# A change to a kernel

A Trainium2 kernel in raw Bass. Each change is traced through the code before it is run; then its result is given, and at the end why.

## The inputs

The reference program's inputs, by name, type and shape:

~~~text
x: float32 [6250, 96]
src: int32 [200000]
dst: int32 [200000]
edge_attr_32: float32 [200000, 32]
L0_gnn_W: float32 [96, 96]
L0_gnn_att_src: float32 [4, 24]
L0_gnn_att_dst: float32 [4, 24]
L0_gnn_gat_bias: float32 [96]
L0_gnn_proj_W: float32 [96, 96]
L0_gnn_proj_b: float32 [96]
L0_gnn_ln_g: float32 [96]
L0_gnn_ln_b: float32 [96]
L1_gnn_W1_msg: float32 [96, 96]
L1_gnn_W1_edge: float32 [32, 96]
L1_gnn_W1_root: float32 [96, 96]
L1_gnn_b1: float32 [96]
L1_gnn_W2_msg: float32 [96, 96]
L1_gnn_W2_edge: float32 [32, 96]
L1_gnn_W2_root: float32 [96, 96]
L1_gnn_b2: float32 [96]
L2_gnn_W1_l: float32 [96, 96]
L2_gnn_b1: float32 [96]
L2_gnn_W1_r: float32 [96, 96]
L2_gnn_W2_l: float32 [96, 96]
L2_gnn_b2: float32 [96]
L2_gnn_W2_r: float32 [96, 96]
L3_gnn_W1: float32 [96, 96]
L3_gnn_b1: float32 [96]
L3_gnn_W2: float32 [96, 96]
L3_gnn_b2: float32 [96]
L3_gnn_W3: float32 [96, 96]
L3_gnn_b3: float32 [96]
~~~

## The kernel

This version passes the check below. Parts that the changes do not touch are left out, as marked.

~~~python
from contextlib import ExitStack
import concourse.bass as bass
from concourse import mybir
P = 128
NODES = 6250
EDGES = 200000
DIM = 96
HEADS = 4
HDIM = DIM // HEADS
EDGE_DIM = 32
NB = -(-NODES // P)
NPAD = NB * P
LAST = NODES - (NB - 1) * P
GB = 7
NG = NB // GB
S = 8
T = -(-EDGES // (P * 2 * S)) * 2 * S
EPAD = P * T
ITERS = T // (2 * S)
HB = 16
HI = 64
HW = HDIM + 1
SW = HEADS * HW
W0 = SW + HEADS
BIG = 1e30
OUT_COLS = 256
F32 = mybir.dt.float32
I32 = mybir.dt.int32
BF16 = mybir.dt.bfloat16
ALU = mybir.AluOpType
ACT = mybir.ActivationFunctionType
AX = mybir.AxisListType
ATT, PROJ, MAX1, MAX2, MEAN1, MEAN2, GCN1, GCN2, GCN3 = range(9)
PHASE_COLS = [W0 + HEADS, DIM] + [2 * DIM] * 4 + [DIM] * 3
PASS_OF_PHASE = {ATT: 0, MAX1: 1, MAX2: 2, MEAN1: 3, MEAN2: 4, GCN1: 5, GCN2: 6, GCN3: 7}
MAX_PASSES = (1, 2)
def out_group_base(phase, kind):
    n = 0
    for f in range(9):
        if f == phase and kind == "rows":
            return n
        n += NG
        if f in PASS_OF_PHASE:
            if f == phase:
                return n
            n += NG
stage_base = out_group_base
def build(nc, x, src, dst, dst_before, edge_attr, att_W, att_src, att_dst, gat_bias, proj_WT, proj_b, ln_g, ln_b,
# ... lines 49 to 51 left out
    def sb(name, shape, dt=F32, stack=ctx):
        return stack.enter_context(nc.sbuf_tensor(name, shape, dt))
    def sem(name):
        return ctx.enter_context(nc.semaphore(name))
    table0 = nc.dram_tensor("table0", (NPAD, W0), F32, kind="Internal").ap()
    table = nc.dram_tensor("table", (NPAD, DIM), F32, kind="Internal").ap()
    hist0 = nc.dram_tensor("hist0", (EPAD, W0), F32, kind="Internal").ap()
    hist = nc.dram_tensor("hist", (EPAD, DIM), F32, kind="Internal").ap()
    ad_nodes = nc.dram_tensor("ad_nodes", (NPAD, HEADS), F32, kind="Internal").ap()
    ad_starts = nc.dram_tensor("ad_starts", (EPAD, HEADS), F32, kind="Internal").ap()
    last_row = nc.dram_tensor("last_row", (HI * P,), F32, kind="Internal").ap()
    start_row = nc.dram_tensor("start_row", (HI * P,), F32, kind="Internal").ap()
    X = sb("X", [P, NB, DIM])
    C = sb("C", [P, NB, DIM])
    TB = sb("TB", [P, NB * W0])
    TB0 = TB[:, :].rearrange("p (b w) -> p b w", w=W0)
    TBW = TB[:, 0:NB * DIM].rearrange("p (b w) -> p b w", w=DIM)
    EG = sb("EG", [P, NB * W0])
    EG0 = EG[:, :].rearrange("p (b w) -> p b w", w=W0)
    EGW = EG[:, 0:NB * DIM].rearrange("p (b w) -> p b w", w=DIM)
    ARENA = sb("ARENA", [P, T * HEADS])
    AD = ARENA[:, :].rearrange("p (t h) -> p t h", h=HEADS)
    ROWB = ARENA[:, 0:NPAD]
    R = ARENA[:, 0:NB * DIM].rearrange("p (b w) -> p b w", w=DIM)
    CQ = ARENA[:, 0:NB * W0].rearrange("p (b w) -> p b w", w=W0)
    SEL = sb("SEL", [P, NPAD])
    SRC = sb("SRC", [P, T], I32)
    same = sb("same", [P, T])
    reset = sb("reset", [P, T])
    G = sb("G", [P, 2, S * W0])
    H = sb("H", [P, 2, S * W0])
    G0 = G[:, :, :].rearrange("p s (k w) -> p s k w", w=W0)
    H0 = H[:, :, :].rearrange("p s (k w) -> p s k w", w=W0)
    GW = G[:, :, 0:S * DIM].rearrange("p s (k w) -> p s k w", w=DIM)
    HWD = H[:, :, 0:S * DIM].rearrange("p s (k w) -> p s k w", w=DIM)
    EA = sb("EA", [EDGE_DIM, 2, S, P])
    idx = sb("idx", [P, 2, S], I32)
    Zs = sb("Zs", [P, S, HEADS])
    Rm = sb("Rm", [P, S + 1, HEADS])
    EX = sb("EX", [P, 2, S, HEADS])
    U = sb("U", [P, SW])
    WR = sb("WR", [DIM, 9, 2 * DIM])
    WE = sb("WE", [EDGE_DIM, 2, DIM])
# ... lines 95 to 98 left out
    XT = sb("XT", [DIM, GB * P])
    STG = sb("STG", [P, GB * P])
# ... lines 101 to 108 left out
    whole = sb("whole", [P, 1])
# ... lines 110 to 123 left out
    rcnt = sb("rcnt", [P, NB])
    dis = sb("dis", [P, NB])
    nf = sb("nf", [P, NB])
    last_i = sb("last_i", [P, NB], I32)
    start_i = sb("start_i", [P, NB], I32)
    ADN = sb("ADN", [P, NB, HEADS])
    zself = sb("zself", [P, NB, HEADS])
    mx = sb("mx", [P, NB, HEADS])
    E3 = sb("E3", [P, 3, NB, HEADS])
    rden = sb("rden", [P, NB, HEADS])
    stat = sb("stat", [P, 2, NB])
    dst0 = sb("dst0", [P, 1], I32)
    F0 = sb("F0", [P, W0 + SW])
    QT = sb("QT", [SW, 4, P])
    Q = sb("Q", [P, W0])
    DST = C[:, :, :].rearrange("p b d -> p (b d)")[:, 0:T].bitcast(I32)
    PREV = C[:, :, :].rearrange("p b d -> p (b d)")[:, T:2 * T].bitcast(I32)
    HILO = C[:, :, :].rearrange("p b d -> p (b d)")[:, 2 * T:3 * T].bitcast(BF16)
    HIB, LOB = HILO[:, 0:T], HILO[:, T:2 * T]
    TMPI = EG[:, 0:T].bitcast(I32)
    OH = EG[:, T:T + HB * (HI + P)].bitcast(BF16)
    OHHI = OH[:, 0:2 * HB * HI].rearrange("p (s k m) -> p s k m", s=2, k=HB)
    OHLO = OH[:, 2 * HB * HI:2 * HB * (HI + P)].rearrange("p (s k m) -> p s k m", s=2, k=HB)
    psX = ctx.enter_context(nc.psum_tensor("psX", [P, 1024], F32))
    psO = ctx.enter_context(nc.psum_tensor("psO", [P, 2048], F32))
    psA = ctx.enter_context(nc.psum_tensor("psA", [P, 512], F32))
    psB = ctx.enter_context(nc.psum_tensor("psB", [P, 512], F32))
    OUTG = psO[:, 0:GB * OUT_COLS].rearrange("p (j c) -> p j c", c=OUT_COLS)
    ETERM = psO[:, :].rearrange("p (s b c) -> p s b c", s=2, b=2)
    psM = [psA, psB]
    inputs_loaded = sem("inputs_loaded")
    pads_zeroed = sem("pads_zeroed")
    consts_made = sem("consts_made")
    filled = sem("filled")
    weights_made = sem("weights_made")
    rows_ready = sem("rows_ready")
    staged = sem("staged")
    transposed = sem("transposed")
    xt_copied = sem("xt_copied")
    out_ready = sem("out_ready")
    out_used = sem("out_used")
    table_made = sem("table_made")
# ... lines 166 to 168 left out
    small_ready = sem("small_ready")
# ... lines 170 to 179 left out
    ad_scattered = sem("ad_scattered")
    ad_loaded = sem("ad_loaded")
    ad_first = sem("ad_first")
    gathered_of = [[sem(f"gathered{s}_passes{c}") for s in range(2)] for c in range(0, 8, 4)]
    idx_ready = [sem("idx_ready0"), sem("idx_ready1")]
    block_done = [sem("block_done0"), sem("block_done1")]
    hist_stored = [sem("hist_stored0"), sem("hist_stored1")]
    ea_loaded = [sem("ea_loaded0"), sem("ea_loaded1")]
# ... lines 188 to 193 left out
    end_free = sem("end_free")
    turn = {e: sem(f"turn_{e}") for e in ("pe", "act", "dve", "pool")}
# ... lines 196 to 198 left out
    N_INPUTS = 0
    block = ctx.enter_context(nc.Block())
    vec_rows = [proj_b, ln_g, ln_b, m1_b, m2_b, s1_b, s2_b, g1_b, g2_b, g3_b]
    PB, LG, LB, B_M1, B_M2, B_S1, B_S2, B_G1, B_G2, B_G3 = range(10)
# ... lines 203 to 218 left out
    ALL_LOADED = 16 * len(input_loads)
    @block.gpsimd
    def _(pool):
        nc.gpsimd.memset(ident[:, :], 0.0).then_inc(turn["pool"], 1)
        nc.gpsimd.memset(upper[:, :], 1.0).then_inc(turn["pool"], 1)
        pool.wait_ge(turn["pool"], 2)
        nc.gpsimd.affine_select(out=ident[:, :], in_=ident[:, :], compare_op=ALU.not_equal, fill=1.0, base=0,
                                pattern=[[-1, P]], channel_multiplier=1).then_inc(consts_made, 1)
        nc.gpsimd.affine_select(out=upper[:, :], in_=upper[:, :], compare_op=ALU.is_gt, fill=0.0, base=0,
                                pattern=[[1, HI]], channel_multiplier=-1).then_inc(consts_made, 1)
        nc.gpsimd.iota(iota_i[:, :], pattern=[[1, P]], base=0, channel_multiplier=0).then_inc(consts_made, 1)
        nc.gpsimd.iota(bound_i[:, :], pattern=[[0, 1]], base=T, channel_multiplier=T).then_inc(consts_made, 1)
        pool.wait_ge(node_idx, 1)
        pool.wait_ge(ad_made, 1)
        pool.wait_ge(starts_zeroed, 16)
        for b in range(NB):
            pool.indirect_dma_start(out=ad_starts, out_offset=bass.IndirectOffsetOnAxis(ap=start_i[:, b:b + 1], axis=0),
                                    in_=ADN[:, b, :], in_offset=None,
                                    bounds_check=EPAD - 1, oob_is_err=False).then_inc(ad_scattered, 16)
        pool.wait_ge(ad_stored, 16)
        pool.wait_ge(ad_loaded, 16)
        pool.indirect_dma_start(out=AD[:, 0, :], out_offset=None, in_=ad_nodes,
                                in_offset=bass.IndirectOffsetOnAxis(ap=dst0[:, 0:1], axis=0)).then_inc(ad_first, 16)
        for q in range(8):
            tab = table0 if q == 0 else table
            rec = hist0 if q == 0 else hist
            width = W0 if q == 0 else DIM
            pool.wait_ge(table_stored, 16 * NG * (q + 1))
            with pool.Fori(0, ITERS) as i:
                for s in range(2):
                    pool.wait_ge(idx_ready[s], i + (q * ITERS + 1))
                    pool.sem_inc(turn["pool"], 1)
                    pool.wait_ge(block_done[s], i + (q * ITERS + 1))
                    pool.sem_inc(turn["pool"], 1)
                    for k in range(S):
                        pool.indirect_dma_start(
                            out=G[:, s, k * width:(k + 1) * width], out_offset=None, in_=tab,
                            in_offset=bass.IndirectOffsetOnAxis(ap=idx[:, s, k:k + 1], axis=0)).then_inc(
                                gathered_of[q // 4][s], 16)
            pool.wait_ge(hist_stored[0], 32 + 16 * ITERS * (q + 1))
            pool.wait_ge(hist_stored[1], 32 + 16 * ITERS * (q + 1))
            pool.wait_ge(end_free, q + 1)
            for b in range(NB):
                pool.indirect_dma_start(
                    out=EG[:, b * width:(b + 1) * width], out_offset=None, in_=rec,
                    in_offset=bass.IndirectOffsetOnAxis(ap=last_i[:, b:b + 1], axis=0)).then_inc(end_gathered, 16)
    @block.sync
    def _(sp):
        sp.wait_ge(pads_zeroed, 1)
        for a, b in input_loads:
# ... lines 269 to 278 left out
        def store_table(q):
            tab = (table0 if q == 0 else table).rearrange("(b p) w -> p b w", p=P)
            tv = TB0 if q == 0 else TBW
            with sp.Fori(0, NG) as g:
                sp.wait_ge(table_made, g + (q * NG + 1))
                sp.dma_start(tab[:, bass.ds(g * GB, GB), :], tv[:, bass.ds(g * GB, GB), :]).then_inc(table_stored, 16)
        def edge_pass(q):
            rec = hv0 if q == 0 else hv
            width = W0 if q == 0 else DIM
            if q in MAX_PASSES:
                for s in range(2):
                    if q == MAX_PASSES[1]:
                        sp.wait_ge(eterm_ready[s], ITERS)
                    sp.dma_start(EA[:, s, :, :], ea[:, s * S:(s + 1) * S, :]).then_inc(ea_loaded[s], 16)
            def store(i, s):
                sp.wait_ge(block_done[s], i + (q * ITERS + 2))
                sp.dma_start(rec[:, bass.ds(i * (2 * S * width) + s * S * width, S * width)],
                             H[:, s, 0:S * width]).then_inc(hist_stored[s], 16)
            if q in MAX_PASSES:
                n0 = MAX_PASSES.index(q) * ITERS
                with sp.Fori(0, ITERS - 1) as i:
                    for s in range(2):
                        store(i, s)
                        sp.wait_ge(eterm_ready[s], i + (n0 + 1))
                        sp.dma_start(EA[:, s, :, :], ea[:, bass.ds(i * (2 * S) + (s * S + 2 * S), S), :]).then_inc(ea_loaded[s], 16)
                for s in range(2):
                    sp.wait_ge(block_done[s], (q + 1) * ITERS + 1)
                    sp.dma_start(rec[:, (T - 2 * S + s * S) * width:(T - 2 * S + s * S + S) * width],
                                 H[:, s, 0:S * width]).then_inc(hist_stored[s], 16)
            else:
                with sp.Fori(0, ITERS) as i:
                    for s in range(2):
                        store(i, s)
# ... lines 312 to 317 left out
        sp.wait_ge(ends_stored, 32)
        sp.dma_start(ROWB, last_row[0:NPAD].partition_broadcast(P)).then_inc(rowb_loaded, 16)
        sp.wait_ge(rowb_used, 1)
        sp.dma_start(ROWB, start_row[0:NPAD].partition_broadcast(P)).then_inc(rowb_loaded, 16)
        sp.wait_ge(rowb_used, 2)
        sp.wait_ge(ad_scattered, 16 * NB)
        sp.dma_start(ARENA[:, :], ad_starts.rearrange("(p t) h -> p (t h)", p=P)).then_inc(ad_loaded, 16)
        for q in range(8):
            if q > 0:
                store_table(q)
            edge_pass(q)
        sp.wait_ge(rows_ready, 9)
        sp.dma_start(out[0:(NB - 1) * P, :].rearrange("(b p) d -> p b d", p=P), X[:, 0:NB - 1, :]).then_inc(out_stored, 16)
        sp.dma_start(out[(NB - 1) * P:NODES, :], X[0:LAST, NB - 1, :]).then_inc(out_stored, 16)
        sp.wait_ge(out_stored, 32)
    @block.tensor
    def _(pe):
        def node_phase(f):
            cols = PHASE_COLS[f]
            base = out_group_base(f, "rows")
            with pe.Fori(0, NG) as g:
                pe.wait_ge(staged, g + (stage_base(f, "rows") + 1))
                pe.sem_inc(turn["pe"], 1)
                for j in range(GB):
                    mm = pe.transpose(psX[0:DIM, j * P:(j + 1) * P], STG[:, j * DIM:(j + 1) * DIM], ident[:, :])
                mm.then_inc(transposed, 1)
                pe.wait_ge(xt_copied, g + (f * NG + 1))
                pe.sem_inc(turn["pe"], 1)
                pe.wait_ge(out_used, g + (base + 1))
                pe.sem_inc(turn["pe"], 1)
                for j in range(GB):
                    mm = pe.matmul(OUTG[:, j, 0:cols], XT[:, j * P:(j + 1) * P], WR[:, f, 0:cols], start=True, stop=True)
                mm.then_inc(out_ready, 1)
        def edge_terms(q):
            n0 = MAX_PASSES.index(q) * ITERS
            pe.wait_ge(out_used, out_group_base({1: MAX1, 2: MAX2}[q], "carry") + 1)
            with pe.Fori(0, ITERS) as i:
                for s in range(2):
                    pe.wait_ge(ea_loaded[s], i * 16 + 16 * (n0 + 1))
                    pe.sem_inc(turn["pe"], 1)
                    pe.wait_ge(block_done[s], i + (q * ITERS + 1))
                    pe.sem_inc(turn["pe"], 1)
                    for k in range(S):
                        mm = pe.matmul(ETERM[:, s, k // 4, (k % 4) * DIM:(k % 4 + 1) * DIM], EA[:, s, k, :],
                                       WE[:, n0 // ITERS, :], start=True, stop=True)
                    mm.then_inc(eterm_ready[s], 1)
        small = [0]
        def carries(f, q):
            def wait_small():
                small[0] += 1
                pe.wait_ge(small_ready, small[0])
            wait_small()
            if q == 0:
                pe.transpose(psA[0:SW, 0:P], F0[:, 0:SW], ident[:, :])
                pe.transpose(psA[0:SW, P:2 * P], F0[:, W0:W0 + SW], ident[:, :]).then_inc(small_done, 1)
                wait_small()
                pe.transpose(psB[:, 0:SW], QT[:, 2, :], ident[0:SW, 0:SW])
                pe.transpose(psB[:, P:P + SW], QT[:, 0, :], ident[0:SW, 0:SW]).then_inc(small_done, 1)
            else:
                pe.transpose(psA[0:DIM, 0:P], HWD[:, 1, S - 1, :], ident[:, :]).then_inc(small_done, 1)
                wait_small()
                pe.transpose(psB[:, 0:DIM], QT[0:DIM, 0, :], ident[0:DIM, 0:DIM]).then_inc(small_done, 1)
            wait_small()
            width = W0 if q == 0 else DIM
            base = out_group_base(f, "carry")
            with pe.Fori(0, NG) as g:
                pe.wait_ge(out_used, g + (base + 1))
                pe.sem_inc(turn["pe"], 1)
                pe.wait_ge(staged, g + (stage_base(f, "carry") + 1))
                pe.sem_inc(turn["pe"], 1)
                for j in range(GB):
                    mm = pe.matmul(OUTG[:, j, 0:width], STG[:, j * P:(j + 1) * P], Q[:, 0:width],
                                   start=True, stop=True)
                mm.then_inc(out_ready, 1)
        pe.wait_ge(consts_made, 4)
        pe.wait_ge(weights_made, 1)
        node_phase(ATT)
        with pe.Fori(0, T // (2 * HB)) as i:
            for s in range(2):
                pe.wait_ge(onehots[s], i + 1)
                for k in range(HB):
                    mm = pe.matmul(psM[s][0:HI, 0:P], OHHI[:, s, k, :], OHLO[:, s, k, :], start=(k == 0), stop=(k == HB - 1))
                mm.then_inc(counted[s], 1)
        small[0] += 1
        pe.wait_ge(small_ready, small[0])
# ... lines 403 to 412 left out
        for b in range(NB):
            mm = pe.matmul(psB[:, b:b + 1], SEL[:, b * P:(b + 1) * P], ones[:, 0:1], start=True, stop=True)
        mm.then_inc(small_done, 1)
        carries(ATT, 0)
        node_phase(PROJ)
        for f in (MAX1, MAX2, MEAN1, MEAN2, GCN1, GCN2, GCN3):
            q = PASS_OF_PHASE[f]
            node_phase(f)
            if q in MAX_PASSES:
                edge_terms(q)
            carries(f, q)
    @block.scalar
    def _(act):
        def node_phase(f):
            rowsrc = X if f in (ATT, MAX1, MEAN1, GCN1) else C
            if f > 0:
                act.wait_ge(rows_ready, f)
            act.wait_ge(out_ready, stage_base(f, "rows")) if f > 0 else None
            act.sem_inc(turn["act"], 1)
            with act.Fori(0, NG) as g:
                nc.scalar.copy(STG[:, 0:GB * DIM].rearrange("p (j d) -> p j d", d=DIM),
                               rowsrc[:, bass.ds(g * GB, GB), :]).then_inc(staged, 1)
                act.wait_ge(transposed, g + (f * NG + 1))
                if f == PROJ:
                    nc.scalar.activation(XT[:, :], psX[0:DIM, 0:GB * P], ACT.Identity, bias=gbT[:, 0:1]).then_inc(xt_copied, 1)
                else:
                    nc.scalar.copy(XT[:, :], psX[0:DIM, 0:GB * P]).then_inc(xt_copied, 1)
        def edge_pass(q):
            with act.Fori(0, ITERS - 1) as i:
                for s in range(2):
                    if q == 0:
                        act.wait_ge(exp_in, i * 2 + (s + 1))
                        nc.scalar.activation(EX[:, :, :, :], EX[:, :, :, :], ACT.Exp).then_inc(exp_done, 1)
                    act.wait_ge(gathered_of[q // 4][s], i * (16 * S) + 16 * S * (q % 4 * ITERS + 1))
                    act.sem_inc(turn["act"], 1)
                    nc.scalar.copy(idx[:, s, :], SRC[:, bass.ds(i * (2 * S) + (2 * S + s * S), S)]).then_inc(idx_ready[s], 1)
            for s in range(2):
                if q == 0:
                    act.wait_ge(exp_in, 2 * (ITERS - 1) + s + 1)
                    nc.scalar.activation(EX[:, :, :, :], EX[:, :, :, :], ACT.Exp).then_inc(exp_done, 1)
                if q < 7:
                    act.wait_ge(gathered_of[q // 4][s], 16 * S * ITERS * (q % 4 + 1))
                    nc.scalar.copy(idx[:, s, :], SRC[:, s * S:(s + 1) * S]).then_inc(idx_ready[s], 1)
        def carries(f):
            with act.Fori(0, NG) as g:
                act.wait_ge(out_ready, g + stage_base(f, "carry"))
                act.sem_inc(turn["act"], 1)
                nc.scalar.copy(STG[:, :], SEL[:, bass.ds(g * (GB * P), GB * P)]).then_inc(staged, 1)
        exps = [2 * ITERS]
        def exp(ap):
            exps[0] += 1
            act.wait_ge(exp_in, exps[0])
            nc.scalar.activation(ap, ap, ACT.Exp).then_inc(exp_done, 1)
        roots = [0]
        def root(ap):
            roots[0] += 1
            act.wait_ge(sqrt_in, roots[0])
            nc.scalar.activation(ap, ap, ACT.Sqrt).then_inc(sqrt_done, 1)
# ... lines 471 to 482 left out
        root(stat[:, 1, :])
        for f in (MAX1, MAX2, MEAN1, MEAN2, GCN1, GCN2, GCN3):
            node_phase(f)
            edge_pass(PASS_OF_PHASE[f])
            carries(f)
            if f in (MAX2, MEAN2, GCN3):
                root(stat[:, 1, :])
    @block.vector
    def _(dve):
        steps = [0, 0]
        def link(ins):
            steps[0] += 1
            ins.then_inc(dve_step, 1)
            dve.wait_ge(dve_step, steps[1] + steps[0])
        def per(v, n, w):
            return v.unsqueeze(2).broadcast_to([P, n, w])
        def row(j, n):
            return rows[:, j:j + 1, :].broadcast_to([P, n, DIM])
        tt = nc.vector.tensor_tensor
        ts = nc.vector.tensor_scalar
        stt = nc.vector.scalar_tensor_tensor
        nc.vector.memset(X[96:P, NB - 1, :], 0.0).then_inc(pads_zeroed, 1)
        link(nc.vector.memset(H[:, :, :], 0.0))
        nc.vector.memset(zero64[:, :], 0.0).then_inc(filled, 1)
        link(nc.vector.memset(ones[:, :], 1.0))
        link(nc.vector.memset(onesrow[:, :], 0.0))
        link(nc.vector.memset(onesrow[:, HDIM:SW:HW], 1.0))
        link(nc.vector.memset(Rm[:, :, :], 0.0))
        link(nc.vector.memset(deg[:, :], 0.0))
        nc.vector.memset(SEL[:, :], 0.0).then_inc(zero_ready, 1)
        dve.wait_ge(consts_made, 4)
        link(nc.vector.tensor_copy(iota_b[:, :], iota_i[:, :]))
        link(nc.vector.tensor_copy(bound[:, 0:1], bound_i[:, :]))
        link(ts(bound[:, 1:2], bound[:, 0:1], float(T), None, ALU.add))
        dve.wait_ge(inputs_loaded, ALL_LOADED)
        link(nc.vector.memset(WR[:, ATT, HDIM:SW:HW], 0.0))
        for j, a in enumerate((0, 1)):
# ... lines 520 to 525 left out
        dve.sem_inc(out_used, 1)
        dve.sem_inc(block_done[0], 1)
        dve.sem_inc(block_done[1], 1)
        link(nc.vector.tensor_copy(dst0[:, :], DST[:, 0:1]))
        link(tt(same[:, :], DST, PREV, ALU.is_equal))
        link(nc.vector.tensor_reduce(whole[:, :], same[:, :], AX.X, ALU.min))
        link(ts(wdiag[:, :], ident[:, :], whole[:, 0:1], None, ALU.mult))
        link(nc.vector.memset(same[:, 0:1], 0.0))
        link(ts(reset[:, :], same[:, :], -1.0, BIG, ALU.add, ALU.mult))
        link(ts(TMPI, DST, 7, None, ALU.logical_shift_right))
        link(nc.vector.tensor_copy(HIB, TMPI))
# ... lines 537 to 568 left out
        base = steps[0]
# ... lines 570 to 582 left out
        steps[0] = base + 4 * (T // (2 * HB))
        steps[1] = 0
        link(nc.vector.tensor_tensor_scan(out=ends[:, :], data0=zero64[:, :], data1=deg[:, :], initial=0.0,
                                          op0=ALU.add, op1=ALU.add))
# ... lines 587 to 627 left out
        small = [4, 4]
        def small_sent():
            small[0] += 1
            dve.sem_inc(small_ready, 1)
        def small_got():
            small[1] += 1
            dve.wait_ge(small_done, small[1])
# ... lines 635 to 638 left out
        def prev_state(view, s, k, w):
            return view[:, s, k - 1, 0:w] if k else view[:, 1 - s, S - 1, 0:w]
        def attention_pass():
            base = steps[0]
            with dve.Fori(0, ITERS) as i:
                for s in range(2):
                    here = bass.ds(i * (2 * S) + s * S, S)
                    steps[1] = i * (2 * ATT_LINKS)
                    dve.wait_ge(gathered_of[0][s], i * (16 * S) + 16 * S)
                    dve.sem_inc(turn["dve"], 1)
                    link(tt(Zs[:, :, :], G0[:, s, :, SW:W0], AD[:, here, :], ALU.add))
                    link(stt(Zs[:, :, :], Zs[:, :, :], 0.2, Zs[:, :, :], ALU.mult, ALU.max))
# ... lines 651 to 673 left out
        ATT_LINKS = 2 + HEADS + 3 + 2 + 1 + 2 * S
        def running_pass(q):
            base = steps[0]
            biggest = q in MAX_PASSES
            mask, op0, op1 = (reset, ALU.add, ALU.max) if biggest else (same, ALU.mult, ALU.add)
            links = S + (2 if biggest else 0)
            with dve.Fori(0, ITERS) as i:
                for s in range(2):
                    steps[1] = i * (2 * links)
                    dve.wait_ge(gathered_of[q // 4][s], i * (16 * S) + 16 * S * (q % 4 * ITERS + 1))
                    dve.sem_inc(turn["dve"], 1)
                    if biggest:
                        dve.wait_ge(eterm_ready[s], i + (MAX_PASSES.index(q) * ITERS + 1))
                        for h in range(2):
                            ks = slice(4 * h, 4 * h + 4)
                            link(tt(GW[:, s, ks, :], GW[:, s, ks, :],
                                    ETERM[:, s, h, 0:4 * DIM].rearrange("p (k w) -> p k w", w=DIM), ALU.add))
                    dve.wait_ge(hist_stored[s], i * 16 + 16 * (q * ITERS + 2))
                    dve.sem_inc(turn["dve"], 1)
                    for k in range(S):
                        link(stt(HWD[:, s, k, :], prev_state(HWD, s, k, DIM), mask[:, bass.ds(i * (2 * S) + (s * S + k), 1)],
                                 GW[:, s, k, :], op0, op1))
                    dve.sem_inc(block_done[s], 1)
                assert steps[0] - base == 2 * links
            steps[0] = base + 2 * links * ITERS
            steps[1] = 0
# ... lines 700 to 753 left out
            steps[1] = 0
            if q in MAX_PASSES:
                link(tt(EGW, EGW, per(valid[:, :], NB, DIM), ALU.mult))
        def layernorm(V, tmp):
            link(nc.vector.reduce_sum(stat[:, 0, :], V, AX.X))
            link(ts(stat[:, 0, :], stat[:, 0, :], 1.0 / DIM, None, ALU.mult))
            link(tt(V, V, per(stat[:, 0, :], NB, DIM), ALU.subtract))
            link(tt(tmp, V, V, ALU.mult))
            link(nc.vector.reduce_sum(stat[:, 1, :], tmp, AX.X))
            link(ts(stat[:, 1, :], stat[:, 1, :], 1.0 / DIM, 1e-5, ALU.mult, ALU.add))
            roots[0] += 1
            dve.sem_inc(sqrt_in, 1)
            dve.wait_ge(sqrt_done, roots[0])
            link(nc.vector.reciprocal(stat[:, 1, :], stat[:, 1, :]))
            link(tt(V, V, per(stat[:, 1, :], NB, DIM), ALU.mult))
        def next_x():
            link(tt(X[:, :, :], X[:, :, :], EGW, ALU.add))
            layernorm(X[:, :, :], EGW)
            dve.sem_inc(rows_ready, 1)
# ... lines 773 to 803 left out
        for f in (MAX1, MAX2, MEAN1, MEAN2, GCN1, GCN2, GCN3):
            q = PASS_OF_PHASE[f]
            node_rows(f)
            dve.sem_inc(end_free, 1)
            running_pass(q)
            carries(f, q)
            if f in (MAX1, MAX2):
                link(tt(EGW, EGW, R, ALU.add))
                act_out = C[:, :, :] if f == MAX1 else EGW
                link(stt(act_out, EGW, 0.01, EGW, ALU.mult, ALU.max))
            elif f in (MEAN1, MEAN2):
                link(tt(EGW, EGW, per(rcnt[:, :], NB, DIM), ALU.mult))
                link(tt(EGW, EGW, R, ALU.add))
                if f == MEAN1:
                    link(ts(C[:, :, :], EGW, 0.0, None, ALU.max))
            else:
                link(tt(EGW, EGW, TBW, ALU.add))
                link(tt(EGW, EGW, per(dis[:, :], NB, DIM), ALU.mult))
                link(tt(EGW, EGW, row({GCN1: B_G1, GCN2: B_G2, GCN3: B_G3}[f], NB), ALU.add))
                if f != GCN3:
                    link(ts(C[:, :, :], EGW, 0.0, None, ALU.max))
            if f in (MAX2, MEAN2, GCN3):
                next_x()
            else:
                dve.sem_inc(rows_ready, 1)
    ctx.close()
_INS = ["x", "src", "dst", "dst_before", "edge_attr", "L0_gnn_W", "L0_gnn_att_src", "L0_gnn_att_dst",
# ... lines 831 to 835 left out
def kernel(**inputs):
# ... lines 837 to 854 left out
    for name in _INS:
        a = _np.ascontiguousarray(laid[name])
        arrays[f"in_{name}"] = a
        args.append(nc.dram_tensor(f"in_{name}", a.shape, _mybir.dt.from_np(a.dtype), kind="ExternalInput").ap())
    args.append(nc.dram_tensor("out_0", (NODES, DIM), F32, kind="ExternalOutput").ap())
# ... lines 860 to 863 left out
~~~

## The check

Each version is built for the chip and then run in the instruction-level simulator with its race detector on. The run must end, and the outputs must be finite and agree with the reference within bounds. A version can fail by a data race, a semaphore race, a deadlock, NaN or inf, wrong values, a read of memory that it has not written, or a refusal by the build. The simulator fills memory that was never written with NaN and refuses most reads of bytes that still belong to an earlier tile. The race detector takes semaphore waits and drains, with what follows from them, as order. Queue order serves between TensorE's matmuls and transposes, except in the row-tile case below; on another engine it does not order a compute instruction's write after an earlier compute instruction's read, whatever the distance. It also counts as data races, when nothing orders them, two engines on one PSUM bank and 32-partition quadrant, reads included; two matmuls from different row tiles of one tiling mode into one bank and quadrant; and two Pool instructions in which different Q7 cores both read or both write the same 16 partitions, the cores being counted from each operand's start partition. A wait on an engine's compute instruction covers its earlier compute instructions. Most reads of SBUF or PSUM bytes last written under another tensor's name are refused, padding included.

## Change 1, to the kernel above

~~~diff
--- before.py
+++ after.py
@@ -24,6 +24,13 @@
 W0 = SW + HEADS
 BIG = 1e30
 OUT_COLS = 256
+CB = NB + 1
+ROW = 64 * P
+KC = 7
+NK = NB // KC
+CS = 4
+COUNT_PASSES = (1, 2)
+assert 2 * CS * ITERS * len(COUNT_PASSES) == T
 F32 = mybir.dt.float32
 I32 = mybir.dt.int32
 BF16 = mybir.dt.bfloat16
@@ -33,6 +40,7 @@
 ATT, PROJ, MAX1, MAX2, MEAN1, MEAN2, GCN1, GCN2, GCN3 = range(9)
 PHASE_COLS = [W0 + HEADS, DIM] + [2 * DIM] * 4 + [DIM] * 3
 PASS_OF_PHASE = {ATT: 0, MAX1: 1, MAX2: 2, MEAN1: 3, MEAN2: 4, GCN1: 5, GCN2: 6, GCN3: 7}
+GATHER_PASSES = 3
 MAX_PASSES = (1, 2)
 def out_group_base(phase, kind):
     n = 0
@@ -57,6 +65,7 @@
     table = nc.dram_tensor("table", (NPAD, DIM), F32, kind="Internal").ap()
     hist0 = nc.dram_tensor("hist0", (EPAD, W0), F32, kind="Internal").ap()
     hist = nc.dram_tensor("hist", (EPAD, DIM), F32, kind="Internal").ap()
+    counts = nc.dram_tensor("counts", (CB * P, ROW), F32, kind="Internal").ap()
     ad_nodes = nc.dram_tensor("ad_nodes", (NPAD, HEADS), F32, kind="Internal").ap()
     ad_starts = nc.dram_tensor("ad_starts", (EPAD, HEADS), F32, kind="Internal").ap()
     last_row = nc.dram_tensor("last_row", (HI * P,), F32, kind="Internal").ap()
@@ -68,6 +77,7 @@
     TBW = TB[:, 0:NB * DIM].rearrange("p (b w) -> p b w", w=DIM)
     EG = sb("EG", [P, NB * W0])
     EG0 = EG[:, :].rearrange("p (b w) -> p b w", w=W0)
+    EGD = EG[:, 0:CB * DIM].rearrange("p (b w) -> p b w", w=DIM)
     EGW = EG[:, 0:NB * DIM].rearrange("p (b w) -> p b w", w=DIM)
     ARENA = sb("ARENA", [P, T * HEADS])
     AD = ARENA[:, :].rearrange("p (t h) -> p t h", h=HEADS)
@@ -75,16 +85,23 @@
     R = ARENA[:, 0:NB * DIM].rearrange("p (b w) -> p b w", w=DIM)
     CQ = ARENA[:, 0:NB * W0].rearrange("p (b w) -> p b w", w=W0)
     SEL = sb("SEL", [P, NPAD])
-    SRC = sb("SRC", [P, T], I32)
-    same = sb("same", [P, T])
-    reset = sb("reset", [P, T])
+    EDG = sb("EDG", [P, 4, T])
+    SRC, CELL = EDG[:, 0, :].bitcast(I32), EDG[:, 3, :].bitcast(I32)
+    same, reset = EDG[:, 1, :], EDG[:, 2, :]
+    CNT = EDG[:, :, :].rearrange("p a t -> p (a t)").rearrange("p (c k m) -> p c k m", c=NK, k=KC)
     G = sb("G", [P, 2, S * W0])
     H = sb("H", [P, 2, S * W0])
     G0 = G[:, :, :].rearrange("p s (k w) -> p s k w", w=W0)
     H0 = H[:, :, :].rearrange("p s (k w) -> p s k w", w=W0)
     GW = G[:, :, 0:S * DIM].rearrange("p s (k w) -> p s k w", w=DIM)
     HWD = H[:, :, 0:S * DIM].rearrange("p s (k w) -> p s k w", w=DIM)
-    EA = sb("EA", [EDGE_DIM, 2, S, P])
+    EAZ = sb("EAZ", [P, 2 * S * P])
+    EA = EAZ[0:EDGE_DIM, :].rearrange("p (s k m) -> p s k m", s=2, k=S)
+    cidx = sb("cidx", [P, 2, CS], I32)
+    count_one = sb("count_one", [P, 2])
+    lead = sb("lead", [P, 1])
+    chunk_f = sb("chunk_f", [P, 1])
+    chunk_i = sb("chunk_i", [P, 1], I32)
     idx = sb("idx", [P, 2, S], I32)
     Zs = sb("Zs", [P, S, HEADS])
     Rm = sb("Rm", [P, S + 1, HEADS])
@@ -127,15 +144,17 @@
     last_i = sb("last_i", [P, NB], I32)
     start_i = sb("start_i", [P, NB], I32)
     ADN = sb("ADN", [P, NB, HEADS])
-    zself = sb("zself", [P, NB, HEADS])
-    mx = sb("mx", [P, NB, HEADS])
-    E3 = sb("E3", [P, 3, NB, HEADS])
-    rden = sb("rden", [P, NB, HEADS])
+    small_G = G[:, :, :].rearrange("p s w -> p (s w)")[:, 0:6 * NB * HEADS].rearrange("p (a b h) -> p a b h", a=6, h=HEADS)
+    E3, zself, mx, rden = small_G[:, 0:3], small_G[:, 3], small_G[:, 4], small_G[:, 5]
     stat = sb("stat", [P, 2, NB])
     dst0 = sb("dst0", [P, 1], I32)
     F0 = sb("F0", [P, W0 + SW])
     QT = sb("QT", [SW, 4, P])
     Q = sb("Q", [P, W0])
+    LEADS = ARENA[:, 0:T]
+    COLF = ARENA[:, T:2 * T]
+    COLI = ARENA[:, 2 * T:3 * T].bitcast(I32)
+    NODE_IOTA = ARENA[:, 0:NPAD].bitcast(I32)
     DST = C[:, :, :].rearrange("p b d -> p (b d)")[:, 0:T].bitcast(I32)
     PREV = C[:, :, :].rearrange("p b d -> p (b d)")[:, T:2 * T].bitcast(I32)
     HILO = C[:, :, :].rearrange("p b d -> p (b d)")[:, 2 * T:3 * T].bitcast(BF16)
@@ -180,7 +199,16 @@
     ad_scattered = sem("ad_scattered")
     ad_loaded = sem("ad_loaded")
     ad_first = sem("ad_first")
-    gathered_of = [[sem(f"gathered{s}_passes{c}") for s in range(2)] for c in range(0, 8, 4)]
+    gathered = [sem("gathered0"), sem("gathered1")]
+    counts_zeroed = sem("counts_zeroed")
+    counted_edges = sem("counted_edges")
+    cells_ready = [sem("cells_ready0"), sem("cells_ready1")]
+    piece_loaded = [sem(f"piece_loaded{c}") for c in range(NK)]
+    pieces_used = sem("pieces_used")
+    sums_ready = [sem("sums_ready0"), sem("sums_ready1")]
+    sums_used = [sem("sums_used0"), sem("sums_used1")]
+    iota_wanted = sem("iota_wanted")
+    iota_made = sem("iota_made")
     idx_ready = [sem("idx_ready0"), sem("idx_ready1")]
     block_done = [sem("block_done0"), sem("block_done1")]
     hist_stored = [sem("hist_stored0"), sem("hist_stored1")]
@@ -228,6 +256,7 @@
                                 pattern=[[1, HI]], channel_multiplier=-1).then_inc(consts_made, 1)
         nc.gpsimd.iota(iota_i[:, :], pattern=[[1, P]], base=0, channel_multiplier=0).then_inc(consts_made, 1)
         nc.gpsimd.iota(bound_i[:, :], pattern=[[0, 1]], base=T, channel_multiplier=T).then_inc(consts_made, 1)
+        nc.gpsimd.iota(chunk_i[:, :], pattern=[[0, 1]], base=0, channel_multiplier=1).then_inc(consts_made, 1)
         pool.wait_ge(node_idx, 1)
         pool.wait_ge(ad_made, 1)
         pool.wait_ge(starts_zeroed, 16)
@@ -239,13 +268,26 @@
         pool.wait_ge(ad_loaded, 16)
         pool.indirect_dma_start(out=AD[:, 0, :], out_offset=None, in_=ad_nodes,
                                 in_offset=bass.IndirectOffsetOnAxis(ap=dst0[:, 0:1], axis=0)).then_inc(ad_first, 16)
-        for q in range(8):
+        count_cells = counts.rearrange("r (c o) -> (r c) o", o=1)
+        def count_edges(column, cells):
+            pool.indirect_dma_start(out=count_cells, out_offset=bass.IndirectOffsetOnAxis(ap=cells, axis=0),
+                                    in_=count_one[:, column:column + 1], in_offset=None,
+                                    compute_op=ALU.add).then_inc(counted_edges, 16)
+        for q in range(GATHER_PASSES):
             tab = table0 if q == 0 else table
             rec = hist0 if q == 0 else hist
             width = W0 if q == 0 else DIM
             pool.wait_ge(table_stored, 16 * NG * (q + 1))
+            if q == COUNT_PASSES[0]:
+                pool.wait_ge(counts_zeroed, 16 * 2 * CB)
+                pool.wait_ge(cells_ready[0], 1)
+                count_edges(0, cidx[:, 0, 0:1])
             with pool.Fori(0, ITERS) as i:
                 for s in range(2):
+                    if q in COUNT_PASSES:
+                        n0 = COUNT_PASSES.index(q) * ITERS
+                        pool.wait_ge(cells_ready[s], i + (n0 + 1))
+                        pool.sem_inc(turn["pool"], 1)
                     pool.wait_ge(idx_ready[s], i + (q * ITERS + 1))
                     pool.sem_inc(turn["pool"], 1)
                     pool.wait_ge(block_done[s], i + (q * ITERS + 1))
@@ -254,7 +296,11 @@
                         pool.indirect_dma_start(
                             out=G[:, s, k * width:(k + 1) * width], out_offset=None, in_=tab,
                             in_offset=bass.IndirectOffsetOnAxis(ap=idx[:, s, k:k + 1], axis=0)).then_inc(
-                                gathered_of[q // 4][s], 16)
+                                gathered[s], 16)
+                        if q in COUNT_PASSES and k % 2 == 1:
+                            pool.wait_ge(counted_edges, i * (16 * 2 * CS) + 16 * (n0 * 2 * CS + s * CS + k // 2 + 1))
+                            pool.sem_inc(turn["pool"], 1)
+                            count_edges(1, cidx[:, s, k // 2:k // 2 + 1])
             pool.wait_ge(hist_stored[0], 32 + 16 * ITERS * (q + 1))
             pool.wait_ge(hist_stored[1], 32 + 16 * ITERS * (q + 1))
             pool.wait_ge(end_free, q + 1)
@@ -262,6 +308,8 @@
                 pool.indirect_dma_start(
                     out=EG[:, b * width:(b + 1) * width], out_offset=None, in_=rec,
                     in_offset=bass.IndirectOffsetOnAxis(ap=last_i[:, b:b + 1], axis=0)).then_inc(end_gathered, 16)
+        pool.wait_ge(iota_wanted, 1)
+        nc.gpsimd.iota(NODE_IOTA, pattern=[[1, NPAD]], base=0, channel_multiplier=0).then_inc(iota_made, 1)
     @block.sync
     def _(sp):
         sp.wait_ge(pads_zeroed, 1)
@@ -322,10 +370,20 @@
         sp.wait_ge(rowb_used, 2)
         sp.wait_ge(ad_scattered, 16 * NB)
         sp.dma_start(ARENA[:, :], ad_starts.rearrange("(p t) h -> p (t h)", p=P)).then_inc(ad_loaded, 16)
-        for q in range(8):
+        for q in range(GATHER_PASSES):
             if q > 0:
                 store_table(q)
             edge_pass(q)
+        sp.wait_ge(counted_edges, 16 * (T + 1))
+        sp.wait_ge(rows_ready, MEAN1)
+        blocks = counts.rearrange("(b p) c -> b p c", p=P)
+        for n in range(8 - GATHER_PASSES):
+            with sp.Fori(0, CB) as b:
+                for c in range(NK):
+                    sp.wait_ge(pieces_used, b * NK + (n * CB * NK + c + 1))
+                    sp.dma_start(CNT[:, c, :, :].rearrange("p k m -> p (k m)"),
+                                 blocks[bass.ds(b, 1), :, c * KC * P:(c + 1) * KC * P].rearrange("a p c -> (a p) c")
+                                 ).then_inc(piece_loaded[c], 16)
         sp.wait_ge(rows_ready, 9)
         sp.dma_start(out[0:(NB - 1) * P, :].rearrange("(b p) d -> p b d", p=P), X[:, 0:NB - 1, :]).then_inc(out_stored, 16)
         sp.dma_start(out[(NB - 1) * P:NODES, :], X[0:LAST, NB - 1, :]).then_inc(out_stored, 16)
@@ -361,6 +419,35 @@
                         mm = pe.matmul(ETERM[:, s, k // 4, (k % 4) * DIM:(k % 4 + 1) * DIM], EA[:, s, k, :],
                                        WE[:, n0 // ITERS, :], start=True, stop=True)
                     mm.then_inc(eterm_ready[s], 1)
+        def sum_by_counts(n):
+            pe.wait_ge(table_made, (n + GATHER_PASSES + 1) * NG)
+            with pe.Fori(0, CB // 2) as i:
+                for half in range(2):
+                    pe.wait_ge(sums_used[half], i + (n * CB // 2 + 1))
+                    pe.sem_inc(turn["pe"], 1)
+                    for c in range(NK):
+                        pe.wait_ge(piece_loaded[c], i * 32 + 16 * (n * CB + half + 1))
+                        for k in range(KC):
+                            b = c * KC + k
+                            mm = pe.matmul(psM[half][:, 0:DIM], CNT[:, c, k, :], TBW[:, b, :],
+                                           start=(b == 0), stop=(b == NB - 1))
+                        if c < NK - 1:
+                            mm.then_inc(pieces_used, 1)
+                    mm.then_inc(sums_ready[half], 1)
+                    pe.wait_ge(sums_ready[half], i + (n * CB // 2 + 1))
+                    pe.sem_inc(pieces_used, 1)
+        def spread_leads(f):
+            small[0] += 1
+            pe.wait_ge(small_ready, small[0])
+            base = out_group_base(f, "carry")
+            with pe.Fori(0, NG) as g:
+                pe.wait_ge(out_used, g + (base + 1))
+                pe.sem_inc(turn["pe"], 1)
+                pe.wait_ge(staged, g + (stage_base(f, "carry") + 1))
+                pe.sem_inc(turn["pe"], 1)
+                for j in range(GB):
+                    mm = pe.matmul(OUTG[:, j, 0:DIM], STG[:, j * P:(j + 1) * P], EGD[:, 0, :], start=True, stop=True)
+                mm.then_inc(out_ready, 1)
         small = [0]
         def carries(f, q):
             def wait_small():
@@ -389,7 +476,7 @@
                     mm = pe.matmul(OUTG[:, j, 0:width], STG[:, j * P:(j + 1) * P], Q[:, 0:width],
                                    start=True, stop=True)
                 mm.then_inc(out_ready, 1)
-        pe.wait_ge(consts_made, 4)
+        pe.wait_ge(consts_made, 5)
         pe.wait_ge(weights_made, 1)
         node_phase(ATT)
         with pe.Fori(0, T // (2 * HB)) as i:
@@ -420,9 +507,13 @@
             node_phase(f)
             if q in MAX_PASSES:
                 edge_terms(q)
-            carries(f, q)
+                carries(f, q)
+            else:
+                sum_by_counts(q - GATHER_PASSES)
+                spread_leads(f)
     @block.scalar
     def _(act):
+        small_of_leads = 4 + 3 * GATHER_PASSES + 1
         def node_phase(f):
             rowsrc = X if f in (ATT, MAX1, MEAN1, GCN1) else C
             if f > 0:
@@ -437,22 +528,43 @@
                     nc.scalar.activation(XT[:, :], psX[0:DIM, 0:GB * P], ACT.Identity, bias=gbT[:, 0:1]).then_inc(xt_copied, 1)
                 else:
                     nc.scalar.copy(XT[:, :], psX[0:DIM, 0:GB * P]).then_inc(xt_copied, 1)
+        def zero_counts(rows64):
+            act.dma_start(counts[rows64, 0:NB * P].rearrange("p (a c) -> p a c", a=NK),
+                          EAZ[0:64, 0:KC * P].unsqueeze(1).broadcast_to([64, NK, KC * P])).then_inc(counts_zeroed, 16)
+        def cell_columns(first, s):
+            nc.scalar.copy(cidx[:, s, :], CELL[:, first]).then_inc(cells_ready[s], 1)
         def edge_pass(q):
+            if q == COUNT_PASSES[0]:
+                for s in range(2):
+                    cell_columns(slice(s * CS, (s + 1) * CS), s)
             with act.Fori(0, ITERS - 1) as i:
+                if q == 0:
+                    zero_counts(bass.ds(i * 64, 64))
                 for s in range(2):
                     if q == 0:
                         act.wait_ge(exp_in, i * 2 + (s + 1))
                         nc.scalar.activation(EX[:, :, :, :], EX[:, :, :, :], ACT.Exp).then_inc(exp_done, 1)
-                    act.wait_ge(gathered_of[q // 4][s], i * (16 * S) + 16 * S * (q % 4 * ITERS + 1))
+                    act.wait_ge(gathered[s], i * (16 * S) + 16 * S * (q * ITERS + 1))
                     act.sem_inc(turn["act"], 1)
                     nc.scalar.copy(idx[:, s, :], SRC[:, bass.ds(i * (2 * S) + (2 * S + s * S), S)]).then_inc(idx_ready[s], 1)
+                    if q in COUNT_PASSES:
+                        n0 = COUNT_PASSES.index(q) * ITERS
+                        act.wait_ge(counted_edges, i * (16 * 2 * CS) + 16 * (n0 * 2 * CS + (s + 1) * CS + 1))
+                        act.sem_inc(turn["act"], 1)
+                        cell_columns(bass.ds(i * (2 * CS) + ((n0 + 1) * 2 * CS + s * CS), CS), s)
+            if q == 0:
+                for r in range(ITERS - 1, 2 * CB):
+                    zero_counts(slice(r * 64, (r + 1) * 64))
             for s in range(2):
                 if q == 0:
                     act.wait_ge(exp_in, 2 * (ITERS - 1) + s + 1)
                     nc.scalar.activation(EX[:, :, :, :], EX[:, :, :, :], ACT.Exp).then_inc(exp_done, 1)
-                if q < 7:
-                    act.wait_ge(gathered_of[q // 4][s], 16 * S * ITERS * (q % 4 + 1))
+                if q < GATHER_PASSES - 1:
+                    act.wait_ge(gathered[s], 16 * S * ITERS * (q + 1))
                     nc.scalar.copy(idx[:, s, :], SRC[:, s * S:(s + 1) * S]).then_inc(idx_ready[s], 1)
+                if q == COUNT_PASSES[0]:
+                    act.wait_ge(counted_edges, 16 * ((ITERS - 1) * 2 * CS + (s + 1) * CS + 1))
+                    cell_columns(slice(ITERS * 2 * CS + s * CS, ITERS * 2 * CS + (s + 1) * CS), s)
         def carries(f):
             with act.Fori(0, NG) as g:
                 act.wait_ge(out_ready, g + stage_base(f, "carry"))
@@ -483,7 +595,10 @@
         root(stat[:, 1, :])
         for f in (MAX1, MAX2, MEAN1, MEAN2, GCN1, GCN2, GCN3):
             node_phase(f)
-            edge_pass(PASS_OF_PHASE[f])
+            if PASS_OF_PHASE[f] < GATHER_PASSES:
+                edge_pass(PASS_OF_PHASE[f])
+            elif f == MEAN1:
+                act.wait_ge(small_ready, small_of_leads)
             carries(f)
             if f in (MAX2, MEAN2, GCN3):
                 root(stat[:, 1, :])
@@ -504,15 +619,20 @@
         nc.vector.memset(X[96:P, NB - 1, :], 0.0).then_inc(pads_zeroed, 1)
         link(nc.vector.memset(H[:, :, :], 0.0))
         nc.vector.memset(zero64[:, :], 0.0).then_inc(filled, 1)
+        link(nc.vector.memset(EAZ[:, :], 0.0))
+        link(nc.vector.memset(count_one[:, 0:1], 0.0))
+        link(nc.vector.memset(count_one[:, 1:2], 1.0))
         link(nc.vector.memset(ones[:, :], 1.0))
         link(nc.vector.memset(onesrow[:, :], 0.0))
         link(nc.vector.memset(onesrow[:, HDIM:SW:HW], 1.0))
         link(nc.vector.memset(Rm[:, :, :], 0.0))
         link(nc.vector.memset(deg[:, :], 0.0))
         nc.vector.memset(SEL[:, :], 0.0).then_inc(zero_ready, 1)
-        dve.wait_ge(consts_made, 4)
+        dve.wait_ge(consts_made, 5)
         link(nc.vector.tensor_copy(iota_b[:, :], iota_i[:, :]))
         link(nc.vector.tensor_copy(bound[:, 0:1], bound_i[:, :]))
+        link(nc.vector.tensor_copy(chunk_f[:, :], chunk_i[:, :]))
+        link(ts(chunk_f[:, :], chunk_f[:, :], -float(P), None, ALU.add))
         link(ts(bound[:, 1:2], bound[:, 0:1], float(T), None, ALU.add))
         dve.wait_ge(inputs_loaded, ALL_LOADED)
         link(nc.vector.memset(WR[:, ATT, HDIM:SW:HW], 0.0))
@@ -526,10 +646,29 @@
         dve.sem_inc(out_used, 1)
         dve.sem_inc(block_done[0], 1)
         dve.sem_inc(block_done[1], 1)
+        dve.sem_inc(pieces_used, NK)
+        dve.sem_inc(sums_used[0], 1)
+        dve.sem_inc(sums_used[1], 1)
         link(nc.vector.tensor_copy(dst0[:, :], DST[:, 0:1]))
         link(tt(same[:, :], DST, PREV, ALU.is_equal))
         link(nc.vector.tensor_reduce(whole[:, :], same[:, :], AX.X, ALU.min))
         link(ts(wdiag[:, :], ident[:, :], whole[:, 0:1], None, ALU.mult))
+        link(nc.vector.tensor_tensor_scan(out=LEADS, data0=same[:, :], data1=same[:, :], initial=1.0,
+                                          op0=ALU.mult, op1=ALU.mult))
+        link(nc.vector.tensor_copy(lead[:, :], DST[:, 0:1]))
+        link(stt(lead[:, :], lead[:, :], 1.0, same[:, 0:1], ALU.add, ALU.mult))
+        link(ts(lead[:, :], lead[:, :], -1.0, None, ALU.add))
+        link(ts(COLF, DST, -1.0, chunk_f[:, 0:1], ALU.mult, ALU.add))
+        link(tt(COLF, COLF, LEADS, ALU.mult))
+        link(tt(COLF, COLF, DST, ALU.add))
+        link(ts(COLI, COLF, float(P), None, ALU.add))
+        link(ts(CELL, COLI, 7, 20, ALU.logical_shift_right, ALU.logical_shift_left))
+        link(ts(COLI, COLI, P - 1, None, ALU.bitwise_and))
+        link(tt(CELL, CELL, COLI, ALU.bitwise_or))
+        link(ts(COLI, SRC, P - 1, 13, ALU.bitwise_and, ALU.logical_shift_left))
+        link(tt(CELL, CELL, COLI, ALU.bitwise_or))
+        link(ts(COLI, SRC, (HI - 1) * P, None, ALU.bitwise_and))
+        link(tt(CELL, CELL, COLI, ALU.bitwise_or))
         link(nc.vector.memset(same[:, 0:1], 0.0))
         link(ts(reset[:, :], same[:, :], -1.0, BIG, ALU.add, ALU.mult))
         link(ts(TMPI, DST, 7, None, ALU.logical_shift_right))
@@ -644,7 +783,7 @@
                 for s in range(2):
                     here = bass.ds(i * (2 * S) + s * S, S)
                     steps[1] = i * (2 * ATT_LINKS)
-                    dve.wait_ge(gathered_of[0][s], i * (16 * S) + 16 * S)
+                    dve.wait_ge(gathered[s], i * (16 * S) + 16 * S)
                     dve.sem_inc(turn["dve"], 1)
                     link(tt(Zs[:, :, :], G0[:, s, :, SW:W0], AD[:, here, :], ALU.add))
                     link(stt(Zs[:, :, :], Zs[:, :, :], 0.2, Zs[:, :, :], ALU.mult, ALU.max))
@@ -680,7 +819,7 @@
             with dve.Fori(0, ITERS) as i:
                 for s in range(2):
                     steps[1] = i * (2 * links)
-                    dve.wait_ge(gathered_of[q // 4][s], i * (16 * S) + 16 * S * (q % 4 * ITERS + 1))
+                    dve.wait_ge(gathered[s], i * (16 * S) + 16 * S * (q * ITERS + 1))
                     dve.sem_inc(turn["dve"], 1)
                     if biggest:
                         dve.wait_ge(eterm_ready[s], i + (MAX_PASSES.index(q) * ITERS + 1))
@@ -754,6 +893,25 @@
             steps[1] = 0
             if q in MAX_PASSES:
                 link(tt(EGW, EGW, per(valid[:, :], NB, DIM), ALU.mult))
+        def sum_by_counts(f, n):
+            with dve.Fori(0, CB // 2) as i:
+                for half in range(2):
+                    dve.wait_ge(sums_ready[half], i + (n * CB // 2 + 1))
+                    ts(EGD[:, bass.ds(i * 2 + half, 1), :], psM[half][:, 0:DIM].unsqueeze(1), 1.0, None,
+                       ALU.mult).then_inc(sums_used[half], 1)
+            for half in range(2):
+                dve.wait_ge(sums_used[half], (n + 1) * CB // 2 + 1)
+            dve.sem_inc(small_ready, 1)
+            base = out_group_base(f, "carry")
+            start = steps[0]
+            with dve.Fori(0, NG) as g:
+                steps[1] = g
+                dve.wait_ge(out_ready, g + (base + 1))
+                dve.sem_inc(turn["dve"], 1)
+                link(tt(EGD[:, bass.ds(g * GB + 1, GB), :], EGD[:, bass.ds(g * GB + 1, GB), :], OUTG[:, :, 0:DIM], ALU.add))
+                dve.sem_inc(out_used, 1)
+            steps[0] = start + NG
+            steps[1] = 0
         def layernorm(V, tmp):
             link(nc.vector.reduce_sum(stat[:, 0, :], V, AX.X))
             link(ts(stat[:, 0, :], stat[:, 0, :], 1.0 / DIM, None, ALU.mult))
@@ -766,7 +924,7 @@
             dve.wait_ge(sqrt_done, roots[0])
             link(nc.vector.reciprocal(stat[:, 1, :], stat[:, 1, :]))
             link(tt(V, V, per(stat[:, 1, :], NB, DIM), ALU.mult))
-        def next_x():
+        def next_x(EGW=EGW):
             link(tt(X[:, :, :], X[:, :, :], EGW, ALU.add))
             layernorm(X[:, :, :], EGW)
             dve.sem_inc(rows_ready, 1)
@@ -804,26 +962,34 @@
         for f in (MAX1, MAX2, MEAN1, MEAN2, GCN1, GCN2, GCN3):
             q = PASS_OF_PHASE[f]
             node_rows(f)
-            dve.sem_inc(end_free, 1)
-            running_pass(q)
-            carries(f, q)
+            EG_F = EGW if q < GATHER_PASSES else EGD[:, 1:CB, :]
+            if q < GATHER_PASSES:
+                dve.sem_inc(end_free, 1)
+                running_pass(q)
+                carries(f, q)
+            else:
+                sum_by_counts(f, q - GATHER_PASSES)
             if f in (MAX1, MAX2):
-                link(tt(EGW, EGW, R, ALU.add))
-                act_out = C[:, :, :] if f == MAX1 else EGW
-                link(stt(act_out, EGW, 0.01, EGW, ALU.mult, ALU.max))
+                link(tt(EG_F, EG_F, R, ALU.add))
+                act_out = C[:, :, :] if f == MAX1 else EG_F
+                link(stt(act_out, EG_F, 0.01, EG_F, ALU.mult, ALU.max))
             elif f in (MEAN1, MEAN2):
-                link(tt(EGW, EGW, per(rcnt[:, :], NB, DIM), ALU.mult))
-                link(tt(EGW, EGW, R, ALU.add))
+                link(tt(EG_F, EG_F, per(rcnt[:, :], NB, DIM), ALU.mult))
+                link(tt(EG_F, EG_F, R, ALU.add))
                 if f == MEAN1:
-                    link(ts(C[:, :, :], EGW, 0.0, None, ALU.max))
+                    link(ts(C[:, :, :], EG_F, 0.0, None, ALU.max))
             else:
-                link(tt(EGW, EGW, TBW, ALU.add))
-                link(tt(EGW, EGW, per(dis[:, :], NB, DIM), ALU.mult))
-                link(tt(EGW, EGW, row({GCN1: B_G1, GCN2: B_G2, GCN3: B_G3}[f], NB), ALU.add))
+                link(tt(EG_F, EG_F, TBW, ALU.add))
+                link(tt(EG_F, EG_F, per(dis[:, :], NB, DIM), ALU.mult))
+                link(tt(EG_F, EG_F, row({GCN1: B_G1, GCN2: B_G2, GCN3: B_G3}[f], NB), ALU.add))
                 if f != GCN3:
-                    link(ts(C[:, :, :], EGW, 0.0, None, ALU.max))
+                    link(ts(C[:, :, :], EG_F, 0.0, None, ALU.max))
+            if f == MAX2:
+                dve.sem_inc(iota_wanted, 1)
+                dve.wait_ge(iota_made, 1)
+                link(ts(SEL[:, :], NODE_IOTA, lead[:, 0:1], None, ALU.is_equal))
             if f in (MAX2, MEAN2, GCN3):
-                next_x()
+                next_x(EG_F)
             else:
                 dve.sem_inc(rows_ready, 1)
     ctx.close()
~~~

### Trace

**1. Hunks in order.**
- Constants: CB=50, ROW=8192, KC=NK=7, CS=4, GATHER_PASSES=3.
- DRAM `counts` (6400 x 8192).
- `EGD` is a view of EG. `EDG` merges SRC, same, reset and CELL, and `CNT` lies over all four.
- `EA` becomes the first 32 partitions of `EAZ`. New: cidx, count_one, lead, chunk_f, chunk_i.
- zself, mx, E3 and rden move into G. LEADS, COLF, COLI and NODE_IOTA lie in ARENA.
- Semaphores: gathered is merged; counts_zeroed, counted_edges, cells_ready, piece_loaded, pieces_used, sums_ready, sums_used and the iota pair are new.
- Pool: an extra iota, three gather passes, accumulating scatters in passes 1 and 2, a closing iota into ARENA.
- SP: three edge passes, then streaming of `counts` into CNT.
- PE: `sum_by_counts` (psA, psB) and `spread_leads` (psO).
- ACT: `zero_counts` DMAs in pass 0, cell columns in passes 1 and 2.
- DVE: CELL arithmetic, `sum_by_counts`, SEL rewritten after MAX2, the tail on EG_F.

**2. Shapes.** NB=49, T=1568, ITERS=98. The assert gives 2\*4\*98\*2=1568, which holds. CNT needs 7\*7\*128=6272=4\*1568. EGD needs 4800 of EG's 5096 columns. small_G needs 1176 of G's 1664. SBUF growth is about 6272-4704 bytes plus small tiles. The merged `gathered` reaches 3\*98\*128=37632, below the 50176 that the old four-pass semaphore reached. These close.

**3. Does CELL address the right element, once per DMA?** COLF is chunk_f (p-128) where LEADS is 1, else DST; adding 128 gives p or DST+128. Bits: (col>>7)<<20, (src&127)<<13, src&8064, col&127. Since 128\*8192=2^20, this is row b\*128+src%128, column (src>>7)\*128+col%128. For destinations kept in order, two partitions sharing a destination in one column make the later partition a lead, and leads use column p. So indices are unique within a DMA, as the Trainium skill's DMA page requires for accumulate-add. Padding values lie in lines of `kernel` left out. Shifts and ORs run on raw bits, so 26-bit cells stay exact.

**4. Are the accumulates serial?** Pass 1, i=0, s=0, k=1 waits `counted_edges` 16, met only by the zero-valued scatter; k=3 waits 32. At i=50, s=1, k=1 the wait is 6400+16\*5=6480, and 405 scatters precede it. Pass 2 begins at 16\*(784+1), exactly pass 1's total plus the first scatter. SP waits 16\*1569 at the end. The chain is serial.

**5. cidx handoff.** cells_ready[s] is 1 before pass 1, 98 after 97 trips, 99 after the tail; pass 2 needs 99 to 196 and its loop supplies 97 more, 196. ACT refills after `counted_edges` 16\*(8i+4(s+1)+1), all four uses complete. Last slice: 96\*8+792+4 to 1568. No cycle: ACT at i-1 waits only for Pool work of i-1. Closed.

**6. Are the zeroing DMAs complete before counting?** There are 97 in the loop plus `range(97, 100)`, 100 in all; Pool's `pool.wait_ge(counts_zeroed, 16 * 2 * CB)` is 1600=100\*16. The destination is ordered. Uncleared columns 6272 to 8191 are not loaded by SP.

**7. Who orders the source of those DMAs?** Each reads `EAZ[0:64, 0:KC * P]`, that is partitions 0 to 63, columns 0 to 895. The memset is linked on DVE early, and PE's `weights_made` wait leads through `transposed` to ACT. The next writer is SP in pass 1:
`sp.dma_start(EA[:, s, :, :], ea[:, s * S:(s + 1) * S, :])`.
For s=0 it writes partitions 0 to 31, columns 0 to 1023, which covers all 896 source columns there.

Does SP wait for the zeroing reads? In pass 1 the `eterm_ready` guard applies only when `q == MAX_PASSES[1]`. Before it, `store_table(1)` waits `table_made`. That wait chains through DVE, PE and ACT compute instructions and so follows the issue of the ACT DMAs, not their completion. The Trainium skill's DMA page gives the full completion count of the semaphore as the sign that a transfer is done, with no order between different DMAs.

**8. Could another wait carry it?** The only wait on `counts_zeroed` is Pool's, placed after `pool.wait_ge(table_stored, 16 * NG * (q + 1))` with q=1. SP issues those table stores and goes straight to the EA load without hearing from Pool again. SP's pass-0 history stores depend on `block_done` from DVE, and Pool's pass-0 waits do not name `counts_zeroed`. Unchanged lines left out cannot name this semaphore, since it is new and the diff lists all its uses. The coverage of earlier instructions on an engine concerns its own work, whereas these are transfers that finish later. The write of EA is therefore unordered with the DMA reads of EAZ, on every schedule. In effect, edge data could also be copied into `counts` instead of zeros.

**9. CNT over EDG.** SP waits for all counted edges and `rows_ready` 4, after MAX2's `next_x`. SRC reads end through idx_ready, gathers and DVE; CELL reads through cells_ready and counted_edges; masks are DVE's own. Closed.

**10. Piece ring.** pieces_used starts at 7. b=1, c=6 needs 14: 7 plus six matmul increments plus the `sem_inc` after `sums_ready`. Piece waits are 16\*(50n+b+1). sums_used begins at 1; 25 trips by two halves give 50 blocks. The matmul writes psA or psB while DVE reads the other, and sums_ready/sums_used separate reuse of one bank. Closed.

**11. Small counts and spreading.** ACT's 14 is 4+9+1, matching DVE's initial 4, three messages in three carries, and one sent by `sum_by_counts`. PE reads EGD[:,0,:] after that message, and DVE first waits both sums_used. OUTG matmuls are single-shot with start=True, so cleared bits in a shared bank harm nothing.

**12. ARENA iota and SEL.** iota_wanted follows the linked read of R. SEL is rewritten after the MAX2 carries, whose out_ready waits cover ACT's SEL reads. Whether zself is written into G before the attention gathers lies in lines left out.

**13. Forecast.** The count algebra, rings and handoffs hold. The one fault established is certain under happens-before: SP's first EA load against ACT's outstanding zeroing reads of EAZ. A reported data race is expected.

Verdict before the run: it fails with a data race (chance of passing: 10 in 100).

### Result

The version failed with a data race.

~~~text
RaceCondition: Single-core race (core 0)
WRITE(EAZ) without proper synchronization with prior op READ(EAZ) that updates counts_zeroed to 1600, but this WRITE only waited on counts_zeroed >= 0. Both are SDMA packets (numbered per (queue, engine) ring, over the whole run, in the order their producers registered them): prior is packets on HWDGE queue of Activation (qActDynamicHW) engines 0,1,2,3,4,5,6,7,8,9,10,11,12,13,14,15 (#99 on engine 0); current is packets on HWDGE queue of SP (qSPDynamicHW) engines 0,1,2,3,4,5,6,7,8,9,10,11,12,13,14,15 (#254 on engine 0): different DMA queues, and nothing but a waited semaphore orders packets acr [cut]
Prior Instruction I-2969 : ACT DMACopy out=[dt.float32@counts_set+51904512:[[8192, 64], [896, 7], [1, 896]]] in=[dt.float32@EAZ_set:[[2048, 64], [0, 7], [1, 896]]] queue=qActDynamicHW mode=Copy oob_is_err=True cce_op=AluOpType.bypass single_packet=False ant_dge_precooked=False  update:S[counts_zeroed]+=16
Current Instruction I-1122 :  SP DMACopy out=[dt.float32@EAZ_set:[[2048, 32], [1, 1024]]] in=[dt.float32@in_edge_attr_set:[[200704, 32], [1, 1024]]] queue=qSPDynamicHW mode=Copy oob_is_err=True cce_op=AluOpType.bypass single_packet=False ant_dge_precooked=True  update:S[ea_loaded0]+=16
~~~

## Trying a fix

Steps 7 and 8 of the trace found this fault. The READ(EAZ) on the Activation queue is a zeroing DMA, completing the total 1600. The WRITE(EAZ) on the SP queue updates ea_loaded0 with s=0 and has waited on counts_zeroed >= 0 only. SP must wait for 1600 itself before its first EA load.

~~~diff
--- before.py
+++ after.py
@@ -335,4 +335,6 @@
             width = W0 if q == 0 else DIM
             if q in MAX_PASSES:
+                if q == MAX_PASSES[0]:
+                    sp.wait_ge(counts_zeroed, 16 * 2 * CB)
                 for s in range(2):
                     if q == MAX_PASSES[1]:
~~~

All 100 zeroing DMAs add 16, so a wait for 1600 puts every read of EAZ before the first EA load, and later loads follow in SP's program. ACT issues these DMAs in pass 0 without needing pass 1 work of SP, so no cycle arises. No memory or semaphore is added. The remaining risk is a fault hidden behind this early stop, in the count stream, the aliases in G and ARENA, or left-out lines. Chance of passing: 80 in 100.

The patched version passed the check.

The run confirms that a wait for 1600 ahead of the first EA load ends the reported race and that no other fault hid behind it; the patched version was not run on a chip. The patch cures the fault. It gives up the overlap of that load with unfinished zeroing. "SP must wait for 1600 itself" is too strong: a wait on ACT before it stages MAX1's rows would likely reach SP through `table_made`. No other printed place needs mending.

## Why change 1 failed

The deciding rule stands in the message ("different DMA queues, and nothing but a waited semaphore orders packets") and in the Trainium skill's DMA page: only the full completion count shows that a transfer is done. Here the reads are on Activation's queue and the write is on SP's, so no ring orders them. In the passing kernel the EA load was safe because no DMA read those bytes as a source of zeros.

A chip lacks the order too: edge features could land in `counts` instead of zeros. How often that would happen has not been measured.

The trace in hindsight. Steps 7 and 8 decided it, and both hold. Recounted: 97+3=100 DMAs and 1600; 16·(8·50+4+1)=6480; 16·785 at the start of pass 2; 14 pieces at b=1, c=6; small count 4+9+1=14.

The first result settles only the EAZ pair. The patched version bears out, in the simulator, the closings on cells, pieces, sums and SEL, and clears step 12's open doubt about small_G.

Step 7's memset-to-ACT order rested partly on left-out lines, since the increment of `weights_made` is not printed. Step 3 left the padding values to `kernel`, also left out.

To carry over. When a change makes an existing buffer the source of asynchronous DMAs, check that each later writer of those bytes is ordered after a wait for those DMAs' full completion count. Without such a wait, a later packet's write in the same ring (one queue of one DMA engine) still comes after an earlier packet's read; between different DMA queues no ring gives that order. A wait by another engine on the destination's behalf does not protect the source unless the writer is ordered after it.
